# Containers for shared tiles and semaphores: a plain class in place of SimpleNamespace, with explicit attribute unpacking in the norm, front and attention helpers

A Trainium2 kernel in raw Bass, reviewed for correctness before it was run.

## The reference

~~~python
import numpy as np
import jax
import jax.numpy as jnp
def _softmax(x, axis=-1):
    return jax.nn.softmax(x, axis=axis)
def _gelu(x):
    return jax.nn.gelu(x, approximate=True)
def _silu(x):
    return jax.nn.silu(x)
def _sigmoid(x):
    return jax.nn.sigmoid(x)
def _layernorm(x, axis=-1, eps=1e-05):
    m = jnp.mean(x, axis=axis, keepdims=True)
    v = jnp.var(x, axis=axis, keepdims=True)
    return (x - m) / jnp.sqrt(v + eps)
def _scatter_add(tgt, idx, src, axis=0):
    return tgt.at[idx].add(src)
def _segment_sum(src, seg, n):
    return jax.ops.segment_sum(src, seg, n)
kernel_name = 'mk_adj_resnorm_d4_adj_r2_5aefa1'
def setup_inputs(seed: int=0):
    np.random.seed(seed)
    _w = jnp.asarray
    def _rec_inputs():
        import jax
        import jax.numpy as jnp
        _gk = jax.random.key(seed)
        x = 7.22e-05 + 1 * jax.random.normal(jax.random.fold_in(_gk, 1), (64, 128, 256), jnp.float32)
        _w = (1.0 + jnp.arange(128, dtype=jnp.float32)) ** (-0.5)
        _w = _w / _w.mean()
        _pij = jnp.clip(0.03125 * _w[:, None] * _w[None, :], 0.0, 1.0)
        _a = jax.random.uniform(jax.random.fold_in(_gk, 2), (64, 128, 128)) < _pij
        _a = jnp.logical_or(_a, jnp.swapaxes(_a, -1, -2))
        _a = jnp.logical_or(_a, jnp.eye(128, dtype=bool))
        _af = _a.astype(jnp.float32)
        _af = _af * jax.random.uniform(jax.random.fold_in(_gk, 3), (64, 128, 128), jnp.float32, 0.05, 1)
        adj = _af
        return (x, adj)
    x, adj = _rec_inputs()
    def _L0_gnn_setup():
        import jax, jax.numpy as jnp
        import numpy as np
        EPS_LN = 1e-05
        def hypergraph_conv(x, adj, W, b):
            N, C, _ = adj.shape
            H = (adj != 0).astype(x.dtype)
            w = adj.reshape(N, -1)[:, :C]
            xw = jnp.einsum('ncd,hd->nch', x, W)
            Dn = jnp.einsum('nce,ne->nc', H, w)
            Dn = jnp.where(Dn > 0, 1.0 / Dn, 0.0)
            Be = H.sum(axis=1)
            Be = jnp.where(Be > 0, 1.0 / Be, 0.0)
            m = Be[:, :, None] * jnp.einsum('nce,nch->neh', H, xw)
            out = Dn[:, :, None] * jnp.einsum('nce,neh->nch', H, m)
            return out + b
        def layer_norm(x, g, b):
            mu = jnp.mean(x, axis=-1, keepdims=True)
            var = jnp.var(x, axis=-1, keepdims=True)
            return (x - mu) * jax.lax.rsqrt(var + EPS_LN) * g + b
        key = jax.random.key(seed)
        ks = jax.random.split(key, 4)
        N, C, Din, Dh, Dout = (16, 512, 256, 512, 256)
        x = jax.random.normal(ks[0], (N, C, Din), dtype=jnp.float32)
        adj = jax.random.uniform(ks[1], (N, C, C), dtype=jnp.float32, minval=0.1, maxval=1.0)
        W1 = jax.random.normal(ks[2], (Dh, Din), dtype=jnp.float32) * (1.0 / np.sqrt(Din))
        b1 = jnp.zeros((Dh,), dtype=jnp.float32)
        gamma = jnp.ones((Dh,), dtype=jnp.float32)
        beta = jnp.zeros((Dh,), dtype=jnp.float32)
        W2 = jax.random.normal(ks[3], (Dout, Dh), dtype=jnp.float32) * (1.0 / np.sqrt(Dh))
        b2 = jnp.zeros((Dout,), dtype=jnp.float32)
        return {'x': x, 'adj': adj, 'W1': W1, 'b1': b1, 'gamma': gamma, 'beta': beta, 'W2': W2, 'b2': b2}
    _L0_gnn_all = _L0_gnn_setup()
    _L0_gnn_in = {k: v for k, v in _L0_gnn_all.items() if k in ('W1', 'b1', 'gamma', 'beta', 'W2', 'b2')}
    del _L0_gnn_all
    def _L1_gnn_setup():
        import jax, jax.numpy as jnp
        import numpy as np
        IN_DIM = 256
        ATT_DIM = 64
        B, N = (4, 2048)
        key = jax.random.key(seed)
        k1, k2, k3, k4 = jax.random.split(key, 4)
        x = jax.random.normal(k1, (B, N, IN_DIM), dtype=jnp.float32)
        adj_matrix = (jax.random.uniform(k2, (B, N, N)) < 0.05).astype(jnp.float32)
        W_qk = jax.random.normal(k3, (2 * ATT_DIM, IN_DIM), dtype=jnp.float32) / np.sqrt(IN_DIM)
        W_v = jax.random.normal(k4, (IN_DIM, IN_DIM), dtype=jnp.float32) / np.sqrt(IN_DIM)
        return {'x': x, 'adj_matrix': adj_matrix, 'W_qk': W_qk, 'W_v': W_v}
    _L1_gnn_all = _L1_gnn_setup()
    _L1_gnn_in = {k: v for k, v in _L1_gnn_all.items() if k in ('W_qk', 'W_v')}
    del _L1_gnn_all
    def _L2_gnn_setup():
        import jax, jax.numpy as jnp
        import numpy as np
        B, N, DIN, DOUT, K = (4, 1024, 256, 256, 3)
        key = jax.random.key(seed)
        ks = jax.random.split(key, 8)
        X = jax.random.normal(ks[0], (B, N, DIN), dtype=jnp.float32)
        A = jax.random.uniform(ks[1], (B, N, N), dtype=jnp.float32)
        Wv = jax.random.normal(ks[2], (DIN, DOUT), dtype=jnp.float32) * 0.02
        bv = jax.random.normal(ks[3], (DOUT,), dtype=jnp.float32) * 0.02
        aw = jax.random.normal(ks[4], (2 * DOUT, 1), dtype=jnp.float32) * 0.05
        ab = jax.random.normal(ks[5], (1,), dtype=jnp.float32) * 0.05
        Wk = jax.random.normal(ks[6], (K, DIN, DOUT), dtype=jnp.float32) * 0.02
        bk = jax.random.normal(ks[7], (K, DOUT), dtype=jnp.float32) * 0.02
        return {'X': X, 'A': A, 'Wv': Wv, 'bv': bv, 'aw': aw, 'ab': ab, 'Wk': Wk, 'bk': bk}
    _L2_gnn_all = _L2_gnn_setup()
    _L2_gnn_in = {k: v for k, v in _L2_gnn_all.items() if k in ('Wv', 'bv', 'aw', 'ab', 'Wk', 'bk')}
    del _L2_gnn_all
    def _L3_gnn_setup():
        import jax, jax.numpy as jnp
        import numpy as np
        B, N, D_IN, D_OUT = (4, 2048, 256, 256)
        key = jax.random.key(seed)
        k1, k2, k3, k4 = jax.random.split(key, 4)
        x = jax.random.normal(k1, (B, N, D_IN), dtype=jnp.float32)
        A_shape = jax.random.uniform(k2, (B, N, N), dtype=jnp.float32)
        w = jax.random.normal(k3, (D_IN, D_OUT), dtype=jnp.float32)
        a = jax.random.normal(k4, (D_OUT,), dtype=jnp.float32)
        return {'x': x, 'A_shape': A_shape, 'w': w, 'a': a}
    _L3_gnn_all = _L3_gnn_setup()
    _L3_gnn_in = {k: v for k, v in _L3_gnn_all.items() if k in ('w', 'a')}
    del _L3_gnn_all
    return {'x': x, 'adj': adj, 'L0_gnn_W1': _L0_gnn_in['W1'], 'L0_gnn_b1': _L0_gnn_in['b1'], 'L0_gnn_gamma': _L0_gnn_in['gamma'], 'L0_gnn_beta': _L0_gnn_in['beta'], 'L0_gnn_W2': _L0_gnn_in['W2'], 'L0_gnn_b2': _L0_gnn_in['b2'], 'L1_gnn_W_qk': _L1_gnn_in['W_qk'], 'L1_gnn_W_v': _L1_gnn_in['W_v'], 'L2_gnn_Wv': _L2_gnn_in['Wv'], 'L2_gnn_bv': _L2_gnn_in['bv'], 'L2_gnn_aw': _L2_gnn_in['aw'], 'L2_gnn_ab': _L2_gnn_in['ab'], 'L2_gnn_Wk': _L2_gnn_in['Wk'], 'L2_gnn_bk': _L2_gnn_in['bk'], 'L3_gnn_w': _L3_gnn_in['w'], 'L3_gnn_a': _L3_gnn_in['a']}
def reference(x, adj, L0_gnn_W1, L0_gnn_b1, L0_gnn_gamma, L0_gnn_beta, L0_gnn_W2, L0_gnn_b2, L1_gnn_W_qk, L1_gnn_W_v, L2_gnn_Wv, L2_gnn_bv, L2_gnn_aw, L2_gnn_ab, L2_gnn_Wk, L2_gnn_bk, L3_gnn_w, L3_gnn_a):
    import jax
    import jax.numpy as jnp
    def _L0_gnn_ref(x, adj, W1, b1, gamma, beta, W2, b2):
        import jax, jax.numpy as jnp
        import numpy as np
        EPS_LN = 1e-05
        def hypergraph_conv(x, adj, W, b):
            N, C, _ = adj.shape
            H = (adj != 0).astype(x.dtype)
            w = adj.reshape(N, -1)[:, :C]
            xw = jnp.einsum('ncd,hd->nch', x, W)
            Dn = jnp.einsum('nce,ne->nc', H, w)
            Dn = jnp.where(Dn > 0, 1.0 / Dn, 0.0)
            Be = H.sum(axis=1)
            Be = jnp.where(Be > 0, 1.0 / Be, 0.0)
            m = Be[:, :, None] * jnp.einsum('nce,nch->neh', H, xw)
            out = Dn[:, :, None] * jnp.einsum('nce,neh->nch', H, m)
            return out + b
        def layer_norm(x, g, b):
            mu = jnp.mean(x, axis=-1, keepdims=True)
            var = jnp.var(x, axis=-1, keepdims=True)
            return (x - mu) * jax.lax.rsqrt(var + EPS_LN) * g + b
        h = jax.nn.relu(hypergraph_conv(x, adj, W1, b1))
        h = layer_norm(h, gamma, beta)
        y = hypergraph_conv(h, adj, W2, b2)
        return y + x
    def _L1_gnn_ref(x, adj_matrix, W_qk, W_v):
        import jax, jax.numpy as jnp
        import numpy as np
        IN_DIM = 256
        ATT_DIM = 64
        B, N = (4, 2048)
        qk = jnp.einsum('bnd,ed->bne', x, W_qk)
        q, k = jnp.split(qk, 2, axis=-1)
        v = jnp.einsum('bnd,ed->bne', x, W_v)
        inv_scale = 1.0 / ATT_DIM ** 0.5
        scores = jnp.einsum('bnd,bmd->bnm', q, k) * inv_scale
        w = jnp.sum(scores * adj_matrix, axis=-1, keepdims=True)
        w = jax.nn.softmax(w, axis=1)
        return w * v
    def _L2_gnn_ref(X, A, Wv, bv, aw, ab, Wk, bk):
        import jax, jax.numpy as jnp
        import numpy as np
        B, N, DIN, DOUT, K = (4, 1024, 256, 256, 3)
        d = Wv.shape[1]
        Xw = X @ Wv + bv
        sj = Xw @ aw[:d, 0]
        si = Xw @ aw[d:, 0]
        e = jax.nn.leaky_relu(sj[:, None, :] + si[:, :, None] + ab[0], negative_slope=0.2)
        alpha_matrix = A * jnp.exp(e)
        transition = alpha_matrix / (jnp.sum(alpha_matrix, axis=-1, keepdims=True) + 1e-12)
        H = jnp.zeros(X.shape[:-1] + (d,), dtype=X.dtype)
        Xk = X
        for k in range(Wk.shape[0]):
            H = H + Xk @ Wk[k] + bk[k]
            Xk = jnp.einsum('bij,bjd->bid', transition, Xk)
        return jax.nn.relu(H)
    def _L3_gnn_ref(x, A_shape, w, a):
        import jax, jax.numpy as jnp
        import numpy as np
        B, N, D_IN, D_OUT = (4, 2048, 256, 256)
        y = x @ w
        s = y @ a
        A = s[..., :, None] + s[..., None, :]
        A = jnp.tanh(A / 8.0) * 8.0
        A = jnp.where(A >= 0, A, 0.1 * A)
        A = jnp.exp(A) * A_shape
        A = A / jnp.sum(A, axis=-1, keepdims=True)
        A = A * jnp.sum(A_shape, axis=-1, keepdims=True)
        out = A @ x @ w
        return out
    x = _layernorm(x + _L0_gnn_ref(x, adj, L0_gnn_W1, L0_gnn_b1, L0_gnn_gamma, L0_gnn_beta, L0_gnn_W2, L0_gnn_b2), axis=-1)
    x = _layernorm(x + _L1_gnn_ref(x, adj, L1_gnn_W_qk, L1_gnn_W_v), axis=-1)
    x = _layernorm(x + _L2_gnn_ref(x, adj, L2_gnn_Wv, L2_gnn_bv, L2_gnn_aw, L2_gnn_ab, L2_gnn_Wk, L2_gnn_bk), axis=-1)
    x = _layernorm(x + _L3_gnn_ref(x, adj, L3_gnn_w, L3_gnn_a), axis=-1)
    return x
_drawn_inputs = setup_inputs
def setup_inputs(seed=0):
    import zlib
    import numpy as np
    out = dict(_drawn_inputs(seed))
    spreads = {'L0_gnn_b1': (0.0, 0.1),
     'L0_gnn_gamma': (1.0, 0.2),
     'L0_gnn_beta': (0.0, 0.1),
     'L0_gnn_b2': (0.0, 0.1)}
    factors = {'L2_gnn_bv': 29.306}
    for name, (base, spread) in spreads.items():
        noise = np.random.default_rng([zlib.crc32(name.encode()), seed]).standard_normal(out[name].shape)
        drawn = base * np.exp(spread * noise) if base else spread * noise
        out[name] = jnp.asarray(drawn.astype(out[name].dtype))
    for name, factor in factors.items():
        out[name] = (out[name] * factor).astype(out[name].dtype)
    return out
~~~

## The kernel before

This version passed the check below.

Parts that the change does not touch are left out, as marked.

~~~python
import numpy as np
import concourse.bass as bass
from concourse import mybir
from contextlib import ExitStack
from types import SimpleNamespace
F32 = mybir.dt.float32
F16 = mybir.dt.float16
ALU = mybir.AluOpType
ACT = mybir.ActivationFunctionType
AX = mybir.AxisListType
GRAPHS, N, D, H = 64, 128, 256, 512
GP = 4
G = GRAPHS // GP
C = GP * N
DT = D // 128
HT = H // 128
QK = 64
EPS = 1e-5
W_SCALE = 64.0
WK_SCALE = 256.0
W3_SCALE = 16.0
CNT_SCALE = 128.0
def upto(g, per, k):
    return g * per + k
def xcols(g):
    return bass.ds(g * (GP * D), GP * D)
def gcols(g, j):
    return bass.ds(g * (GP * D) + j * D, D)
def acols(g):
    return bass.ds(g * C, C)
def over_groups(eng, step, lead, lag):
    first = 4 if lag else 2
    for g in range(-lead, first):
        step(g, g % 2, lambda k, g=g: 0 <= g + k < G)
    with eng.Fori(first // 2, G // 2 - 1) as pair:
        step(pair * 2, 0, lambda k: True)
        step(pair * 2 + 1, 1, lambda k: True)
    for g in range(G - 2, G + lag):
        step(g, g % 2, lambda k, g=g: 0 <= g + k < G)
def reused(g, back=2):
    return not isinstance(g, int) or g >= back
def triple(nc, out, lhs, rhs, start=True, stop=True, **kw):
    nc.tensor.matmul(out, lhs[0], rhs[1], start=start, stop=False, **kw)
    nc.tensor.matmul(out, lhs[1], rhs[0], start=False, stop=False, **kw)
    return nc.tensor.matmul(out, lhs[0], rhs[0], start=False, stop=stop, **kw)
def build(nc, x, adj, W1, b1, gamma, beta, W2, b2, W_qk, W_v, Wv, bv, aw, ab, Wk, bk, w3, a3, out,
          layers=4):
    ctx = ExitStack()
    with ctx:
        def sb(name, shape, dt=F32):
            return ctx.enter_context(nc.sbuf_tensor(name, shape, dt))
        def halves(name, shape):
            return [sb(f"{name}_{s}", shape, F16) for s in ("hi", "lo")]
        K = SimpleNamespace()
        K.bank = [ctx.enter_context(nc.psum_tensor(f"bank{i}", [128, 512], F32)) for i in range(8)]
        K.x = sb("x_resident", [128, GRAPHS * D])
        K.at = sb("adjT_resident", [128, GRAPHS * N])
        K.asum = sb("adj_row_sums", [128, GRAPHS])
        K.ident = sb("ident", [128, 128])
        K.ident16 = sb("ident16", [128, 128], F16)
        K.ones = sb("ones", [128, 128])
        K.ones16 = sb("ones16", [128, 128], F16)
        K.minus_half, K.quarter, K.inv_d, K.eps, K.eps_quarter = (
            sb(name, [128, GP]) for name in ("minus_half", "quarter", "inv_d", "eps", "eps_quarter"))
        K.w1 = halves("W1T", [128, DT, H])
        K.w2 = halves("W2T", [128, HT, D + 1])
        K.qkv = halves("qkvT", [128, DT, 2 * QK + D])
        K.wk = halves("Wk", [128, DT, 3 * D + 2])
        K.w3 = halves("w3", [128, DT, D + 1])
        K.b1 = sb("b1_col", [128, HT])
        K.w2beta = sb("W2beta_rows", [128, D])
        K.edge_bias = sb("edge_bias", [128, 1])
        K.b2row = sb("b2_parts", [128, D], F16)
        K.bkrow = sb("bk_parts", [128, D], F16)
        K.xd = x.rearrange("g n d -> n g d")
        K.ad = adj.rearrange("g n e -> n g e")
        K.od = out.rearrange("g n d -> n g d")
        setup(nc, K, W1, b1, gamma, beta, W2, b2, W_qk, W_v, Wv, bv, aw, ab, Wk, bk, w3, a3)
        layer0(nc, K)
        if layers >= 2:
            layer1(nc, K)
        if layers >= 3:
            layer2(nc, K)
        if layers >= 4:
            layer3(nc, K)
        else:
            with nc.semaphore("out_done") as out_done, nc.Block() as block:
                @block.sync
                def _(sp):
                    sp.dma_start(K.od, K.x[:, :].rearrange("p (g d) -> p g d", g=GRAPHS)).then_inc(out_done, 16)
                    sp.wait_ge(out_done, 16)
def setup(nc, K, W1, b1, gamma, beta, W2, b2, W_qk, W_v, Wv, bv, aw, ab, Wk, bk, w3, a3):
    ctx = ExitStack()
    with ctx:
        def sb(name, shape, dt=F32):
            return ctx.enter_context(nc.sbuf_tensor(name, shape, dt))
        def sem(name):
            return ctx.enter_context(nc.semaphore(name))
        w1n, w2n = sb("w1n", [128, HT, D]), sb("w2n", [128, DT, H])
        wqn, wvn = sb("wqn", [128, D]), sb("wvn", [128, DT, D])
        gam, bet = sb("gam", [128, HT]), sb("bet", [128, HT])
        b2n, bkn = sb("b2n", [128, D]), sb("bkn", [128, 3, D])
        l2v, l2k = sb("l2v", [128, DT, D]), sb("l2k", [128, 3, DT, D])
# ... lines 104 to 236 left out
def layer0(nc, K):
    ctx = ExitStack()
    with ctx:
        def sb(name, shape, dt=F32):
            return ctx.enter_context(nc.sbuf_tensor(name, shape, dt))
        def sem(name):
            return ctx.enter_context(nc.semaphore(name))
        def halves(name, shape):
            return [sb(f"{name}_{s}", shape, F16) for s in ("hi", "lo")]
        bank = K.bank
        b_adj, b_gram = bank[0], bank[1]
# ... lines 248 to 266 left out
        L = norm(nc, ctx, "l0")
# ... lines 268 to 271 left out
        deg_ps, gram_ps, dinv_ok, dbc_ps, dbc_sb, pf_ok, p_hi, p_lo = map(
            sem, ("deg_ps", "gram_ps", "dinv_ok", "dbc_ps", "dbc_sb", "pf_ok", "p_hi", "p_lo"))
        x_hi, x_lo, px_ps, px_hi, px_lo = map(sem, ("x_hi", "x_lo", "px_ps", "px_hi", "px_lo"))
        hid_ps, hf_ok, h_hi, h_sq, h_lo, hq_half, hqs_ok = map(
            sem, ("hid_ps", "hf_ok", "h_hi", "h_sq", "h_lo", "hq_half", "hqs_ok"))
# ... lines 277 to 280 left out
        with nc.Block() as block:
            @block.sync
            def _(sp):
                def load(g, p, has):
                    if has(0):
# ... lines 286 to 289 left out
                        if reused(g):
                            sp.wait_ge(x_lo, upto(g - 2, 1, 1))
                        sp.dma_start(K.x[:, xcols(g)].rearrange("p (g d) -> p g d", g=GP),
                                     K.xd[:, gs, :]).then_inc(x_in[p], 16)
                over_groups(sp, load, 0, 0)
            @block.tensor
            def _(pe):
# ... lines 297 to 336 left out
                def mix_x(g, p):
                    pe.wait_ge(x_hi, upto(g, 1, 1))
                    pe.wait_ge(x_lo, upto(g, 1, 1))
                    pe.wait_ge(p_hi, upto(g, 1, 1))
                    pe.wait_ge(p_lo, upto(g, 1, 1))
                    for d in range(DT):
                        if reused(g, 2):
                            pe.wait_ge(L.pre_ok, upto(g - 2, 2, d + 1))
                        elif g == 1:
                            pe.wait_ge(px_lo, upto(0, 2, d + 1))
# ... lines 347 to 364 left out
                def mix_z(g, p, last):
                    for i in range(2):
# ... lines 367 to 369 left out
                        else:
                            pe.wait_ge(L.pre_ok, upto(g - 1, 2, i + 1))
                        for jj in range(2):
                            j = 2 * i + jj
# ... lines 374 to 402 left out
            def _(act):
# ... lines 404 to 417 left out
                def step(g, p, has):
# ... lines 419 to 425 left out
                    if has(1):
# ... lines 427 to 429 left out
                        act.activation(xs[q][0][:], K.x[:, xcols(g + 1)].rearrange("p (g d) -> p g d", g=GP),
                                       ACT.Copy).then_inc(x_hi, 1)
                    if has(0):
                        hidden(g, 2)
# ... lines 434 to 472 left out
            def _(dve):
# ... lines 474 to 544 left out
                def layer_out(g):
                    for i in range(2):
                        dve.wait_ge(y_ps, upto(g, 2, i + 1))
                        if reused(g, 1):
                            dve.wait_ge(L.x_new, upto(g - 1, GP, GP))
                        dve.scalar_tensor_tensor(L.pre[:, 2 * i:2 * i + 2, :].rearrange("p a b -> p (a b)"),
                                                 b_mix[i][:], 0.5, K.x[:, bass.ds(g * (GP * D) + i * 2 * D, 2 * D)],
                                                 ALU.mult, ALU.add).then_inc(L.pre_ok, 1)
                    norm_rows(L, dve, g, 2)
                def hidden_norm(g):
# ... lines 555 to 582 left out
                        hidden_low(g, 3)
                    if has(1):
                        operator(g + 1, q)
                        operator_low(g + 1, q)
                    if has(-1):
                        layer_out(g - 1)
                        norm_shift(L, dve, g - 1)
                    if has(1):
                        mixed_low(g + 1, q)
                    if has(0):
                        hidden_norm(g)
                        normalise(g)
                over_groups(dve, step, 1, 1)
            @block.gpsimd
            def _(pool):
                def step(g, p, has):
                    q = 1 - p
                    if has(1):
                        pool.wait_ge(x_hi, upto(g + 1, 1, 1))
                        if reused(g + 1):
                            pool.wait_ge(px_ps, upto(g - 1, 2, 2))
                        pool.tensor_tensor(xs[q][1][:], K.x[:, xcols(g + 1)].rearrange("p (g d) -> p g d", g=GP),
                                           xs[q][0][:], ALU.subtract).then_inc(x_lo, 1)
                    if has(0):
                        for i in range(2):
                            pool.wait_ge(h_sq, upto(g, HT, 2 * i + 2))
                            if reused(g, 1):
                                pool.wait_ge(hqs_ok, upto(g - 1, 1, 1))
                            pool.tensor_tensor(hq2[:, i, :], hq[:, 2 * i, :], hq[:, 2 * i + 1, :],
                                               ALU.add).then_inc(hq_half, 1)
                        pool.wait_ge(hq_half, upto(g, 2, 2))
                        if reused(g, 1):
                            pool.wait_ge(z_ps, upto(g - 1, GP, GP))
                        pool.tensor_tensor(hqs[:], hq2[:, 0, :], hq2[:, 1, :], ALU.add).then_inc(hqs_ok, 1)
                    if has(-1):
                        norm_power(K, L, pool, g - 1, K.eps_quarter)
                    if has(0):
                        pool.wait_ge(zvar_ok, upto(g, 3, 3))
                        if reused(g, 1):
                            pool.wait_ge(zn_ok, upto(g - 1, GP, GP))
                        pool.tensor_tensor(zrs[:], zvar[:], K.minus_half[:], ALU.pow).then_inc(zrs_ok, 1)
                        for j in range(GP):
                            pool.wait_ge(z_hi, upto(g, GP, j + 1))
                            if reused(g, 1):
                                pool.wait_ge(y_ps, upto(g - 1, 2, 2))
                            pool.tensor_tensor(zs[1][:, j, :], zn[:, j, :], zs[0][:, j, :],
                                               ALU.subtract).then_inc(z_lo, 1)
                over_groups(pool, step, 1, 1)
def norm(nc, ctx, tag):
    tiles = {name: ctx.enter_context(nc.sbuf_tensor(f"{tag}_{name}", [128, *cols], F32))
             for name, cols in (("pre", [GP, D]), ("st", [GP, 6]), ("msum", [GP]), ("mdiff", [GP]), ("m2", [GP]),
                                ("dd", [GP]), ("ddn", [GP]), ("var", [GP]), ("varn", [GP]), ("veps", [GP]),
                                ("rstd", [GP]), ("nmr", [GP]))}
    sems = {name: ctx.enter_context(nc.semaphore(f"{tag}_{name}"))
            for name in ("pre_ok", "st_ok", "agg", "rstd_ok", "nmr_ok", "x_new")}
    return SimpleNamespace(**tiles, **sems)
def norm_rows(L, dve, g, per=GP):
    for j in range(GP):
        if j % (GP // per) == 0:
            dve.wait_ge(L.pre_ok, upto(g, per, j // (GP // per) + 1))
        if j == 0 and reused(g, 1):
            dve.wait_ge(L.agg, upto(g - 1, 8, 8))
        dve.bn_stats(L.st[:, j, :], L.pre[:, j, :]).then_inc(L.st_ok, 1)
def norm_power(K, L, pool, g, eps):
    pool.wait_ge(L.st_ok, upto(g, GP, GP))
    if reused(g, 1):
        pool.wait_ge(L.nmr_ok, upto(g - 1, 1, 1))
    pool.tensor_tensor(L.msum[:], L.st[:, :, 1], L.st[:, :, 4], ALU.add).then_inc(L.agg, 1)
    pool.tensor_tensor(L.mdiff[:], L.st[:, :, 1], L.st[:, :, 4], ALU.subtract).then_inc(L.agg, 1)
    pool.tensor_tensor(L.m2[:], L.st[:, :, 2], L.st[:, :, 5], ALU.add).then_inc(L.agg, 1)
    pool.wait_ge(L.agg, upto(g, 8, 2))
    pool.tensor_tensor(L.dd[:], L.mdiff[:], L.mdiff[:], ALU.mult).then_inc(L.agg, 1)
    pool.wait_ge(L.agg, upto(g, 8, 4))
    pool.tensor_tensor(L.ddn[:], L.dd[:], K.quarter[:], ALU.mult).then_inc(L.agg, 1)
    pool.tensor_tensor(L.var[:], L.m2[:], K.inv_d[:], ALU.mult).then_inc(L.agg, 1)
    pool.wait_ge(L.agg, upto(g, 8, 6))
    pool.tensor_tensor(L.varn[:], L.var[:], L.ddn[:], ALU.add).then_inc(L.agg, 1)
    pool.wait_ge(L.agg, upto(g, 8, 7))
    pool.tensor_tensor(L.veps[:], L.varn[:], eps[:], ALU.add).then_inc(L.agg, 1)
    pool.wait_ge(L.agg, upto(g, 8, 8))
    if reused(g, 1):
        pool.wait_ge(L.x_new, upto(g - 1, GP, GP))
    pool.tensor_tensor(L.rstd[:], L.veps[:], K.minus_half[:], ALU.pow).then_inc(L.rstd_ok, 1)
def norm_shift(L, dve, g):
    dve.wait_ge(L.rstd_ok, upto(g, 1, 1))
    if reused(g, 1):
        dve.wait_ge(L.x_new, upto(g - 1, GP, GP))
    dve.scalar_tensor_tensor(L.nmr[:], L.msum[:], -0.5, L.rstd[:], ALU.mult, ALU.mult).then_inc(L.nmr_ok, 1)
def norm_apply(K, L, act, g):
    act.wait_ge(L.nmr_ok, upto(g, 1, 1))
    for j in range(GP):
        act.activation(K.x[:, gcols(g, j)], L.pre[:, j, :], ACT.Identity,
                       bias=L.nmr[:, j:j + 1], scale=L.rstd[:, j:j + 1]).then_inc(L.x_new, 1)
def front(nc, K, ctx, tag):
    F = SimpleNamespace(**{name: ctx.enter_context(nc.semaphore(f"{tag}_{name}"))
                           for name in ("x_hi", "x_lo", "xT_ps", "xT_sb")})
    F.xs = [[ctx.enter_context(nc.sbuf_tensor(f"{tag}_x{p}_{s}", [128, GP, D], F16)) for s in ("hi", "lo")]
            for p in range(2)]
    F.xT = [[ctx.enter_context(nc.sbuf_tensor(f"{tag}_xT{p}_{s}", [128, DT, C], F16)) for s in ("hi", "lo")]
            for p in range(2)]
    return F
def x_high(K, F, act, g, p):
    if reused(g):
        act.wait_ge(F.xT_ps, upto(g - 2, 2, 2))
    act.activation(F.xs[p][0][:], K.x[:, xcols(g)].rearrange("p (g d) -> p g d", g=GP),
                   ACT.Copy).then_inc(F.x_hi, 1)
def x_low(K, F, pool, g, p):
    pool.wait_ge(F.x_hi, upto(g, 1, 1))
    if reused(g):
        pool.wait_ge(F.xT_ps, upto(g - 2, 2, 2))
    pool.tensor_tensor(F.xs[p][1][:], K.x[:, xcols(g)].rearrange("p (g d) -> p g d", g=GP),
                       F.xs[p][0][:], ALU.subtract).then_inc(F.x_lo, 1)
def transpose_x(K, F, pe, g, p, banks):
    for s, ready in ((0, F.x_hi), (1, F.x_lo)):
        pe.wait_ge(ready, upto(g, 1, 1))
        if reused(g, 1):
            pe.wait_ge(F.xT_sb, upto(g - 1, 2, s + 1))
        o = banks[s][:].bitcast(F16)
        for d in range(DT):
            for j in range(GP):
                m = pe.transpose(o[:, d * C + j * N:d * C + (j + 1) * N],
                                 F.xs[p][s][:, j, d * 128:(d + 1) * 128], K.ident16[:])
        m.then_inc(F.xT_ps, 1)
def copy_xT(K, F, dve, g, p, banks, s, readers):
    dve.wait_ge(F.xT_ps, upto(g, 2, s + 1))
    if reused(g):
        dve.wait_ge(readers[0], upto(g - 2, readers[1], readers[1]))
    dve.tensor_copy(F.xT[p][s][:].rearrange("p d c -> p (d c)"), banks[s][:].bitcast(F16)).then_inc(F.xT_sb, 1)
def layer1(nc, K):
    ctx = ExitStack()
    with ctx:
        def sb(name, shape, dt=F32):
            return ctx.enter_context(nc.sbuf_tensor(f"l1_{name}", shape, dt))
        def sem(name):
            return ctx.enter_context(nc.semaphore(f"l1_{name}"))
        bank = K.bank
        b_xT, b_qkv, b_ak, b_sm = bank[0:2], bank[2:6], bank[6], bank[7]
        F, L = front(nc, K, ctx, "l1"), norm(nc, ctx, "l1")
        qkv = [sb(f"qkv{p}", [128, GP, 2 * QK + D]) for p in range(2)]
        ks = [sb("k_hi", [128, GP, QK + 1], F16), sb("k_lo", [128, GP, QK + 1], F16)]
        ats = [[sb(f"adjT{p}_{s}", [128, C], F16) for s in ("hi", "lo")] for p in range(2)]
        qa, w = sb("qa", [128, GP, QK]), sb("w", [128, GP])
        wmax, wneg, wexp, wsum = sb("wmax", [GP, 1]), sb("wneg", [GP, 1]), sb("wexp", [GP, N]), sb("wsum", [GP, 1])
        wsc, wrec, wn, wgt = sb("wsc", [GP, 1]), sb("wrec", [GP, 1]), sb("wn", [GP, N]), sb("wgt", [128, GP])
        qkv_ps, qkv_sb, k_hi, k_lo, a_hi, a_lo, k_one, ak_ps = map(
# ... lines 728 to 731 left out
        SC = 1.0 / (W_SCALE * W_SCALE * QK ** 0.5)
        with nc.Block() as block:
            @block.tensor
            def _(pe):
                def project(g, p, j):
                    if j == 0:
                        pe.wait_ge(F.xT_sb, upto(g, 2, 2))
                    if reused(g, 1):
                        pe.wait_ge(qkv_sb, upto(g - 1, GP, j + 1))
# ... lines 741 to 785 left out
            def _(act):
                def step(g, p, has):
# ... lines 788 to 790 left out
                    if has(0):
# ... lines 792 to 794 left out
                        for j in range(GP):
                            act.wait_ge(qkv_ps, upto(g, GP, j + 1))
                            if reused(g):
                                act.wait_ge(L.pre_ok, upto(g - 2, GP, j + 1))
                            act.activation(qkv[p][:, j, :], b_qkv[j][:, 0:2 * QK + D],
                                           ACT.Copy).then_inc(qkv_sb, 1)
# ... lines 801 to 814 left out
            def _(dve):
                def residual(g, p):
                    dve.wait_ge(wB_ps, upto(g, 1, 1))
                    if reused(g, 1):
                        dve.wait_ge(L.pre_ok, upto(g - 1, GP, GP))
                        dve.wait_ge(L.x_new, upto(g - 1, GP, GP))
                    dve.tensor_copy(wgt[:], b_sm[:, N:N + GP]).then_inc(wgt_ok, 1)
                    dve.wait_ge(wgt_ok, upto(g, 1, 1))
                    for j in range(GP):
                        dve.scalar_tensor_tensor(L.pre[:, j, :], qkv[p][:, j, 2 * QK:], wgt[:, j:j + 1],
                                                 K.x[:, gcols(g, j)], ALU.mult, ALU.add).then_inc(L.pre_ok, 1)
                def scores(g, p):
                    dve.wait_ge(ak_ps, upto(g, 1, 1))
# ... lines 828 to 845 left out
                    dve.wait_ge(wexp_ok, upto(g, 1, 1))
                    dve.tensor_scalar(wsc[:], wsum[:], W_SCALE, None, ALU.mult).then_inc(wrec_ok, 1)
                    dve.wait_ge(wrec_ok, upto(g, 2, 1))
                    dve.reciprocal(wrec[:], wsc[:]).then_inc(wrec_ok, 1)
                    dve.wait_ge(wrec_ok, upto(g, 2, 2))
                    if reused(g, 1):
                        dve.wait_ge(wB_ps, upto(g - 1, 1, 1))
                    dve.tensor_scalar(wn[:], wexp[:], wrec[:], None, ALU.mult).then_inc(wn_ok, 1)
                dve.memset(ks[0][:, :, QK:QK + 1], 1.0).then_inc(k_one, 1)
                dve.memset(ks[1][:, :, QK:QK + 1], 0.0).then_inc(k_one, 1)
                def step(g, p, has):
                    q = 1 - p
                    if has(-2):
                        residual(g - 2, p)
                    if has(-1):
                        scores(g - 1, q)
                    if has(1):
                        copy_xT(K, F, dve, g + 1, q, b_xT, 0, (qkv_ps, GP))
                    if has(-1):
                        maximum(g - 1)
                    if has(1):
                        copy_xT(K, F, dve, g + 1, q, b_xT, 1, (qkv_ps, GP))
                    if has(-1):
                        softmax(g - 1)
                    if has(-2):
                        norm_rows(L, dve, g - 2)
                        norm_shift(L, dve, g - 2)
                over_groups(dve, step, 1, 2)
            @block.gpsimd
            def _(pool):
                def step(g, p, has):
                    if has(2):
                        x_low(K, F, pool, g + 2, p)
                    if has(0):
                        pool.wait_ge(a_hi, upto(g, 1, 1))
                        if reused(g):
                            pool.wait_ge(ak_ps, upto(g - 2, 1, 1))
                        pool.tensor_tensor(ats[p][1][:], K.at[:, acols(g)], ats[p][0][:],
                                           ALU.subtract).then_inc(a_lo, 1)
                    if has(-2):
                        norm_power(K, L, pool, g - 2, K.eps)
                    if has(0):
                        pool.wait_ge(k_hi, upto(g, 1, 1))
                        if reused(g, 1):
                            pool.wait_ge(ak_ps, upto(g - 1, 1, 1))
                        pool.tensor_tensor(ks[1][:, :, 0:QK], qkv[p][:, :, QK:2 * QK], ks[0][:, :, 0:QK],
                                           ALU.subtract).then_inc(k_lo, 1)
                over_groups(pool, step, 2, 2)
def attention_front(nc, K, ctx, tag, width):
    S = SimpleNamespace(**{name: ctx.enter_context(nc.semaphore(f"{tag}_{name}"))
                           for name in ("s_ps", "s_hi", "s_lo", "s_bias", "sj_ps", "t_ok", "e_ok", "u_ok")})
    S.s = [ctx.enter_context(nc.sbuf_tensor(f"{tag}_s_{s}", [128, GP], F16)) for s in ("hi", "lo")]
    S.bias = ctx.enter_context(nc.sbuf_tensor(f"{tag}_bias", [128, GP], F32))
    S.t = ctx.enter_context(nc.sbuf_tensor(f"{tag}_t", [128, C], F32))
    S.lr = ctx.enter_context(nc.sbuf_tensor(f"{tag}_lr", [128, C], F32))
    S.e = ctx.enter_context(nc.sbuf_tensor(f"{tag}_e", [128, C], F32))
    S.u = ctx.enter_context(nc.sbuf_tensor(f"{tag}_u", [128, C], F32))
    S.width = width
    return S
def node_scores(nc, K, F, S, pe, g, p, b, weights, column):
    pe.wait_ge(F.xT_sb, upto(g, 2, 2))
    if reused(g, 1):
        pe.wait_ge(S.s_lo, upto(g - 1, 1, 1))
        pe.wait_ge(S.s_bias, upto(g - 1, 1, 1))
    for j in range(GP):
        for d in range(DT):
            m = triple(nc, b[:, j * S.width:(j + 1) * S.width], [s[:, d, j * N:(j + 1) * N] for s in F.xT[p]],
                       [w[:, d, column:column + S.width] for w in weights], start=d == 0, stop=d == DT - 1)
    m.then_inc(S.s_ps, 1)
def split_scores(S, dve, g, b):
    dve.wait_ge(S.s_ps, upto(g, 1, 1))
    if reused(g, 1):
        dve.wait_ge(S.sj_ps, upto(g - 1, 1, 1))
    sj = b[:, 0:GP * S.width].rearrange("p (g s) -> p g s", g=GP)[:, :, 0]
    dve.tensor_copy(S.s[0][:], sj).then_inc(S.s_hi, 1)
    dve.wait_ge(S.s_hi, upto(g, 1, 1))
    dve.tensor_tensor(S.s[1][:], sj, S.s[0][:], ALU.subtract).then_inc(S.s_lo, 1)
def spread_scores(nc, K, S, pe, g, b, free, per):
    pe.wait_ge(S.s_lo, upto(g, 1, 1))
    if reused(g, 1):
        pe.wait_ge(free, upto(g - 1, per, per))
    for j in range(GP):
        for s in (1, 0):
            m = pe.matmul(b[:, j * N:(j + 1) * N], S.s[s][:, j:j + 1].to_broadcast([128, 128]),
                          K.ident16[:], start=s == 1, stop=s == 0)
    m.then_inc(S.sj_ps, 1)
def layer2(nc, K):
    ctx = ExitStack()
    with ctx:
        def sb(name, shape, dt=F32):
            return ctx.enter_context(nc.sbuf_tensor(f"l2_{name}", shape, dt))
        def sem(name):
            return ctx.enter_context(nc.semaphore(f"l2_{name}"))
        bank = K.bank
        b_xT, b_far, b_near, b_s, b_t = bank[0:2], bank[2], bank[3:6], bank[6], bank[7]
        F, L, S = front(nc, K, ctx, "l2"), norm(nc, ctx, "l2"), attention_front(nc, K, ctx, "l2", 2)
        adjn = [sb(f"adj{p}", [128, GP, N]) for p in range(2)]
        rsum, reps, rinv = sb("rsum", [128, GP]), sb("reps", [128, GP]), sb("rinv", [128, GP])
        tf = sb("tf", [128, C])
        ts = [sb("T_hi", [128, C], F16), sb("T_lo", [128, C], F16)]
# ... lines 946 to 956 left out
        with nc.Block() as block:
            @block.sync
            def _(sp):
                def load(g, p, has):
                    if has(0):
                        if reused(g):
                            sp.wait_ge(S.u_ok, upto(g - 2, 1, 1))
                        sp.dma_start(adjn[p][:], K.ad[:, bass.ds(g * GP, GP), :]).then_inc(adj_in[p], 16)
                over_groups(sp, load, 0, 0)
            @block.tensor
            def _(pe):
                def project(g, p, j, n):
                    if j == 0:
                        pe.wait_ge(F.xT_sb, upto(g, 2, 2))
                    if j >= 1 or reused(g, 1):
                        pe.wait_ge(far_lo, upto(g, GP, j))
# ... lines 973 to 996 left out
                def transpose_T(g):
                    pe.wait_ge(t_hi, upto(g, 1, 1))
                    pe.wait_ge(t_lo, upto(g, 1, 1))
                    pe.wait_ge(S.t_ok, upto(g, GP, GP))
                    o = b_t[:].bitcast(F16)
                    for s in range(2):
# ... lines 1003 to 1034 left out
            def _(act):
                def logits(g):
                    act.wait_ge(S.sj_ps, upto(g, 1, 1))
                    act.wait_ge(S.s_bias, upto(g, 1, 1))
                    if reused(g, 1):
                        act.wait_ge(lr_ok, upto(g - 1, 1, 1))
                    for j in range(GP):
                        act.activation(S.t[:, j * N:(j + 1) * N], b_t[:, j * N:(j + 1) * N], ACT.Identity,
                                       bias=S.bias[:, j:j + 1], scale=1.0 / WK_SCALE).then_inc(S.t_ok, 1)
                def far_high(g, j):
                    act.wait_ge(far_ps, upto(g, GP, j + 1))
# ... lines 1046 to 1053 left out
                def relu(g, j, n):
                    act.wait_ge(out_ps, upto(g, GP, j + 1))
                    if reused(g, 1):
                        act.wait_ge(L.pre_ok, upto(g - 1, GP, j + 1))
                    act.activation(hr[:, j, :], b_near[n][:, D:2 * D], ACT.Relu,
                                   scale=1.0 / WK_SCALE).then_inc(hr_ok, 1)
                def step(g, p, has):
# ... lines 1061 to 1071 left out
                    if has(1):
                        act.wait_ge(lr_ok, upto(g + 1, 1, 1))
                        if reused(g + 1, 1):
                            act.wait_ge(S.u_ok, upto(g, 1, 1))
                        act.activation(S.e[:], S.lr[:], ACT.Exp).then_inc(S.e_ok, 1)
                    if has(0):
                        mid_high(g, 1, 1)
# ... lines 1079 to 1096 left out
            def _(dve):
# ... lines 1098 to 1108 left out
                def residual(g, j):
                    dve.wait_ge(hr_ok, upto(g, GP, j + 1))
                    if reused(g, 1):
                        dve.wait_ge(L.x_new, upto(g - 1, GP, GP))
                    dve.tensor_tensor(L.pre[:, j, :], hr[:, j, :], K.x[:, gcols(g, j)],
                                      ALU.add).then_inc(L.pre_ok, 1)
                def scores(g):
                    split_scores(S, dve, g, b_s)
                    if reused(g, 1):
                        dve.wait_ge(S.t_ok, upto(g - 1, GP, GP))
                    si = b_s[:, 0:2 * GP].rearrange("p (g s) -> p g s", g=GP)[:, :, 1]
                    dve.tensor_scalar(S.bias[:], si, 1.0 / WK_SCALE, K.edge_bias[:], ALU.mult,
                                      ALU.add).then_inc(S.s_bias, 1)
                def leaky(g):
                    dve.wait_ge(S.t_ok, upto(g, GP, GP))
                    if reused(g, 1):
                        dve.wait_ge(S.e_ok, upto(g - 1, 1, 1))
                    dve.scalar_tensor_tensor(S.lr[:], S.t[:], 0.2, S.t[:], ALU.mult, ALU.max).then_inc(lr_ok, 1)
                def transition(g, p):
                    dve.wait_ge(S.e_ok, upto(g, 1, 1))
                    dve.wait_ge(adj_in[p], 8 * (g - p) + 16)
                    if reused(g, 1):
                        dve.wait_ge(tf_ok, upto(g - 1, 1, 1))
                    dve.tensor_tensor(S.u[:], S.e[:], adjn[p][:].rearrange("p g n -> p (g n)"),
                                      ALU.mult).then_inc(S.u_ok, 1)
                    dve.wait_ge(S.u_ok, upto(g, 1, 1))
                    u = S.u[:].rearrange("p (g n) -> p g n", g=GP)
                    dve.tensor_reduce(rsum[:], u, AX.X, ALU.add).then_inc(rsum_ok, 1)
# ... lines 1137 to 1198 left out
def layer3(nc, K):
    ctx = ExitStack()
    with ctx:
        def sb(name, shape, dt=F32):
            return ctx.enter_context(nc.sbuf_tensor(f"l3_{name}", shape, dt))
        def sem(name):
            return ctx.enter_context(nc.semaphore(f"l3_{name}"))
        bank = K.bank
        b_xT, b_s, b_t, b_xw, b_out = bank[0:2], bank[2], bank[3], bank[4:6], bank[6:8]
        F, L, S = front(nc, K, ctx, "l3"), norm(nc, ctx, "l3"), attention_front(nc, K, ctx, "l3", 1)
# ... lines 1209 to 1215 left out
        with nc.Block() as block:
            @block.sync
            def _(sp):
                def store(g, p, has):
                    if has(0):
                        sp.wait_ge(L.x_new, upto(g, GP, GP))
                        sp.dma_start(K.od[:, bass.ds(g * GP, GP), :], res[p][:]).then_inc(stored_p[p], 16)
                over_groups(sp, store, 0, 0)
# ... lines 1224 to 1226 left out
            def _(pe):
# ... lines 1228 to 1235 left out
                def aggregate(g, p, j):
# ... lines 1237 to 1243 left out
                    if j >= 2 or reused(g, 1):
                        pe.wait_ge(L.pre_ok, upto(g, GP, j - 1))
                    triple(nc, b_out[j % 2][:, 0:D + 1], [s[:, j * N:(j + 1) * N] for s in us[p]],
                           [s[:, j, :] for s in xw]).then_inc(out_ps, 1)
                def step(g, p, has):
# ... lines 1249 to 1260 left out
                    if has(1):
                        spread_scores(nc, K, S, pe, g + 1, b_t, S.t_ok, GP)
                    if has(0):
                        aggregate(g, p, 1)
# ... lines 1265 to 1268 left out
            def _(act):
# ... lines 1270 to 1274 left out
                def step(g, p, has):
# ... lines 1276 to 1281 left out
                    if has(-1):
                        act.wait_ge(L.nmr_ok, upto(g - 1, 1, 1))
                        if reused(g - 1):
                            act.wait_ge(stored_p[q], 8 * ((g - 1) - q))
                        for j in range(GP):
                            act.activation(res[q][:, j, :], L.pre[:, j, :], ACT.Identity,
                                           bias=L.nmr[:, j:j + 1], scale=L.rstd[:, j:j + 1]).then_inc(L.x_new, 1)
                    if has(1):
                        act.wait_ge(S.sj_ps, upto(g + 1, 1, 1))
                        act.wait_ge(S.s_bias, upto(g + 1, 1, 1))
                        if reused(g + 1, 1):
                            act.wait_ge(lr_ok, upto(g, 1, 1))
                        for j in range(GP):
                            act.activation(S.t[:, j * N:(j + 1) * N], b_t[:, j * N:(j + 1) * N], ACT.Tanh,
                                           bias=S.bias[:, j:j + 1], scale=0.125).then_inc(S.t_ok, 1)
                        act.wait_ge(lr_ok, upto(g + 1, 1, 1))
                        if reused(g + 1, 1):
                            act.wait_ge(S.u_ok, upto(g, 1, 1))
                        act.activation(S.e[:], S.lr[:], ACT.Exp, scale=8.0).then_inc(S.e_ok, 1)
                        act.wait_ge(S.u_ok, upto(g + 1, 1, 1))
                        if reused(g + 1):
                            act.wait_ge(out_ps, upto(g - 1, GP, GP))
# ... lines 1304 to 1306 left out
            def _(dve):
# ... lines 1308 to 1313 left out
                def scores(g):
                    split_scores(S, dve, g, b_s)
                    if reused(g, 1):
                        dve.wait_ge(S.t_ok, upto(g - 1, GP, GP))
                    dve.tensor_scalar(S.bias[:], b_s[:, 0:GP], 0.125, None, ALU.mult).then_inc(S.s_bias, 1)
                def weights(g):
                    dve.wait_ge(S.t_ok, upto(g, GP, GP))
                    if reused(g, 1):
                        dve.wait_ge(S.e_ok, upto(g - 1, 1, 1))
                    dve.scalar_tensor_tensor(S.lr[:], S.t[:], 0.1, S.t[:], ALU.mult, ALU.max).then_inc(lr_ok, 1)
                    dve.wait_ge(S.e_ok, upto(g, 1, 1))
                    if reused(g, 1):
                        dve.wait_ge(u_hi, upto(g - 1, 1, 1))
                        dve.wait_ge(u_lo, upto(g - 1, 1, 1))
                    dve.tensor_tensor(S.u[:], S.e[:], K.at[:, acols(g)], ALU.mult).then_inc(S.u_ok, 1)
                def residual(g, j):
                    dve.wait_ge(out_ps, upto(g, GP, j + 1))
# ... lines 1331 to 1337 left out
                    if reused(g, 1):
                        dve.wait_ge(L.x_new, upto(g - 1, GP, GP))
                    dve.scalar_tensor_tensor(L.pre[:, j, :], b[:, 0:D], rfac[:, j:j + 1], K.x[:, gcols(g, j)],
                                             ALU.mult, ALU.add).then_inc(L.pre_ok, 1)
                dve.memset(xw[0][:, :, D:D + 1], 1.0).then_inc(one_ok, 1)
                dve.memset(xw[1][:, :, D:D + 1], 0.0).then_inc(one_ok, 1)
# ... lines 1344 to 1382 left out
_INS = ['x', 'adj', 'L0_gnn_W1', 'L0_gnn_b1', 'L0_gnn_gamma', 'L0_gnn_beta', 'L0_gnn_W2', 'L0_gnn_b2',
        'L1_gnn_W_qk', 'L1_gnn_W_v', 'L2_gnn_Wv', 'L2_gnn_bv', 'L2_gnn_aw', 'L2_gnn_ab', 'L2_gnn_Wk',
        'L2_gnn_bk', 'L3_gnn_w', 'L3_gnn_a']
def kernel(**inputs):
    import concourse.bacc as bacc
    from concourse.bass_utils import run_bass_kernel_spmd
    nc = bacc.Bacc("TRN2", target_bir_lowering=False, num_devices=1)
    arrays, args = {}, []
    for name in _INS:
        a = np.ascontiguousarray(inputs[name])
        arrays[f"in_{name}"] = a
        args.append(nc.dram_tensor(f"in_{name}", a.shape, mybir.dt.from_np(a.dtype), kind="ExternalInput").ap())
    out = nc.dram_tensor("out", (GRAPHS, N, D), F32, kind="ExternalOutput").ap()
    build(nc, *args, out)
    r = run_bass_kernel_spmd(nc, [arrays], core_ids=[0])
    return r.results[0]["out"]
~~~

## The change

The kernel keeps groups of SBUF tiles and semaphores in small attribute holders: `K` for the whole build, `L` for the layer norm, `F` for the split-and-transpose front, and `S` for the attention front. This change replaces `SimpleNamespace` with a local `Parts` class and spells out each attribute on the left of an unpacking assignment instead of building it from a dictionary. Shapes, names, dtypes and allocation order are meant to stay the same, so the instruction stream should not change.

~~~diff
--- before.py
+++ after.py
@@ -1,9 +1,8 @@
 import numpy as np
 import concourse.bass as bass
 from concourse import mybir
 from contextlib import ExitStack
-from types import SimpleNamespace
 F32 = mybir.dt.float32
 F16 = mybir.dt.float16
 ALU = mybir.AluOpType
 ACT = mybir.ActivationFunctionType
@@ -19,8 +18,10 @@
 W_SCALE = 64.0
 WK_SCALE = 256.0
 W3_SCALE = 16.0
 CNT_SCALE = 128.0
+class Parts:
+    pass
 def upto(g, per, k):
     return g * per + k
 def xcols(g):
     return bass.ds(g * (GP * D), GP * D)
@@ -50,9 +51,9 @@
         def sb(name, shape, dt=F32):
             return ctx.enter_context(nc.sbuf_tensor(name, shape, dt))
         def halves(name, shape):
             return [sb(f"{name}_{s}", shape, F16) for s in ("hi", "lo")]
-        K = SimpleNamespace()
+        K = Parts()
         K.bank = [ctx.enter_context(nc.psum_tensor(f"bank{i}", [128, 512], F32)) for i in range(8)]
         K.x = sb("x_resident", [128, GRAPHS * D])
         K.at = sb("adjT_resident", [128, GRAPHS * N])
         K.asum = sb("adj_row_sums", [128, GRAPHS])
@@ -628,15 +629,18 @@
                             pool.tensor_tensor(zs[1][:, j, :], zn[:, j, :], zs[0][:, j, :],
                                                ALU.subtract).then_inc(z_lo, 1)
                 over_groups(pool, step, 1, 1)
 def norm(nc, ctx, tag):
-    tiles = {name: ctx.enter_context(nc.sbuf_tensor(f"{tag}_{name}", [128, *cols], F32))
-             for name, cols in (("pre", [GP, D]), ("st", [GP, 6]), ("msum", [GP]), ("mdiff", [GP]), ("m2", [GP]),
-                                ("dd", [GP]), ("ddn", [GP]), ("var", [GP]), ("varn", [GP]), ("veps", [GP]),
-                                ("rstd", [GP]), ("nmr", [GP]))}
-    sems = {name: ctx.enter_context(nc.semaphore(f"{tag}_{name}"))
-            for name in ("pre_ok", "st_ok", "agg", "rstd_ok", "nmr_ok", "x_new")}
-    return SimpleNamespace(**tiles, **sems)
+    L = Parts()
+    L.pre, L.st = (ctx.enter_context(nc.sbuf_tensor(f"{tag}_{name}", [128, GP, cols], F32))
+                   for name, cols in (("pre", D), ("st", 6)))
+    L.msum, L.mdiff, L.m2, L.dd, L.ddn, L.var, L.varn, L.veps, L.rstd, L.nmr = (
+        ctx.enter_context(nc.sbuf_tensor(f"{tag}_{name}", [128, GP], F32))
+        for name in ("msum", "mdiff", "m2", "dd", "ddn", "var", "varn", "veps", "rstd", "nmr"))
+    L.pre_ok, L.st_ok, L.agg, L.rstd_ok, L.nmr_ok, L.x_new = (
+        ctx.enter_context(nc.semaphore(f"{tag}_{name}"))
+        for name in ("pre_ok", "st_ok", "agg", "rstd_ok", "nmr_ok", "x_new"))
+    return L
 def norm_rows(L, dve, g, per=GP):
     for j in range(GP):
         if j % (GP // per) == 0:
             dve.wait_ge(L.pre_ok, upto(g, per, j // (GP // per) + 1))
@@ -673,10 +677,11 @@
     for j in range(GP):
         act.activation(K.x[:, gcols(g, j)], L.pre[:, j, :], ACT.Identity,
                        bias=L.nmr[:, j:j + 1], scale=L.rstd[:, j:j + 1]).then_inc(L.x_new, 1)
 def front(nc, K, ctx, tag):
-    F = SimpleNamespace(**{name: ctx.enter_context(nc.semaphore(f"{tag}_{name}"))
-                           for name in ("x_hi", "x_lo", "xT_ps", "xT_sb")})
+    F = Parts()
+    F.x_hi, F.x_lo, F.xT_ps, F.xT_sb = (ctx.enter_context(nc.semaphore(f"{tag}_{name}"))
+                                        for name in ("x_hi", "x_lo", "xT_ps", "xT_sb"))
     F.xs = [[ctx.enter_context(nc.sbuf_tensor(f"{tag}_x{p}_{s}", [128, GP, D], F16)) for s in ("hi", "lo")]
             for p in range(2)]
     F.xT = [[ctx.enter_context(nc.sbuf_tensor(f"{tag}_xT{p}_{s}", [128, DT, C], F16)) for s in ("hi", "lo")]
             for p in range(2)]
@@ -891,10 +896,12 @@
                         pool.tensor_tensor(ks[1][:, :, 0:QK], qkv[p][:, :, QK:2 * QK], ks[0][:, :, 0:QK],
                                            ALU.subtract).then_inc(k_lo, 1)
                 over_groups(pool, step, 2, 2)
 def attention_front(nc, K, ctx, tag, width):
-    S = SimpleNamespace(**{name: ctx.enter_context(nc.semaphore(f"{tag}_{name}"))
-                           for name in ("s_ps", "s_hi", "s_lo", "s_bias", "sj_ps", "t_ok", "e_ok", "u_ok")})
+    S = Parts()
+    S.s_ps, S.s_hi, S.s_lo, S.s_bias, S.sj_ps, S.t_ok, S.e_ok, S.u_ok = (
+        ctx.enter_context(nc.semaphore(f"{tag}_{name}"))
+        for name in ("s_ps", "s_hi", "s_lo", "s_bias", "sj_ps", "t_ok", "e_ok", "u_ok"))
     S.s = [ctx.enter_context(nc.sbuf_tensor(f"{tag}_s_{s}", [128, GP], F16)) for s in ("hi", "lo")]
     S.bias = ctx.enter_context(nc.sbuf_tensor(f"{tag}_bias", [128, GP], F32))
     S.t = ctx.enter_context(nc.sbuf_tensor(f"{tag}_t", [128, C], F32))
     S.lr = ctx.enter_context(nc.sbuf_tensor(f"{tag}_lr", [128, C], F32))
~~~

## The check

The check is the build for the chip, then a run in the instruction-level simulator with its race detector on. The run must end, and the outputs must be finite and agree with the reference within bounds. The ways it can end:

A. it passes
B. a data race: two accesses to the same memory (SBUF, PSUM or DRAM) that nothing orders, a PSUM bank conflict among them
C. a semaphore race: a wait that different increments can meet, or an increment or clear that is not ordered with a wait and can change what the wait sees
D. deadlock or hang: instructions wait on each other for ever, whether the build finds the cycle, the simulator stops, or the run times out
E. NaN or inf turns up in an output or on the way
F. wrong values: finite, but they differ from the reference by more than the check allows
G. a read of memory that was never written or still holds another tile's data, or an access out of bounds
H. the build refuses the kernel: no space, an operand or instruction that the hardware rules do not allow, or a check of the builder such as low-precision accumulation
I. the chip stops the program with an error

## The review, before the run

No engine body is edited. The change can matter only through what each attribute is bound to, the order and size of allocations, and whether the Python still runs.

**Positional binding, the main risk.** The dictionaries bound by key, while the new code binds by position. A swapped pair would exchange two semaphores or two tiles without any complaint. Each list was compared item by item.
- Norm tiles: `L.pre, L.st` takes `("pre", D), ("st", 6)`.
- Norm small tiles: ten targets, `msum, mdiff, m2, dd, ddn, var, varn, veps, rstd, nmr`, against ten strings in the same order.
- Norm semaphores: six targets, `pre_ok, st_ok, agg, rstd_ok, nmr_ok, x_new`, against six strings in the same order.
- Front: `x_hi, x_lo, xT_ps, xT_sb`, four against four, same order.
- Attention front: `s_ps, s_hi, s_lo, s_bias, sj_ps, t_ok, e_ok, u_ok`, eight against eight, same order. `S.bias` (tile) and `S.s_bias` (semaphore) stay distinct.

A count mismatch would raise at unpacking, and there is none.

**Shapes.** `pre` was `[128, *[GP, D]]` = [128, 4, 256] and is now `[128, GP, cols]` with cols = 256. `st` was [128, 4, 6] and still is, so `L.st[:, :, 1]` through `L.st[:, :, 5]` stay in range. The ten small tiles are [128, 4] in both versions. All are F32.

**Allocation order and space.** Norm still allocates `pre`, `st`, the ten small tiles, then the six semaphores. A generator is consumed left to right at the unpacking, so the sequence of `enter_context` calls is the same. Front still takes its semaphores before `xs` and `xT`, and attention front before `S.s`. Per partition, norm uses 4096 + 96 + 10 × 16 bytes before any padding, the same as before. SBUF addresses, semaphore numbers and release order on the `ExitStack` are therefore unchanged. The tensor name strings `f"{tag}_{name}"` are also unchanged, so no name collision is new.

**Lifetime.** The context managers are entered on `ctx`, not on the generator. Exhausting the generator frees nothing early.

**Semaphore counts.** These follow from unchanged helper bodies.
- `agg` receives msum, mdiff, m2, dd, ddn, var, varn, veps, which is 8 per group. The waits use `upto(g, 8, 2/4/6/7/8)`, and the reuse wait in `norm_rows` is `upto(g - 1, 8, 8)`.
- `st_ok` rises by 4 per group against `upto(g, GP, GP)`.
- `rstd_ok` and `nmr_ok` rise by 1.
- `x_new` rises by 4, in `norm_apply` and in layer 3's store path.
- `xT_ps` rises by 2 per group, one for each half, against `upto(g, 2, s + 1)`.

Each semaphore name still denotes its own object, so these sums hold as they did in the version that passed.

**PSUM, DMA and numerics.** `K.bank` is assigned by an unchanged line on the new `K`. No bank assignment, matmul flag, DMA, dtype or constant changes. No tile gains a read before its first write.

**Python validity.** `Parts` is defined at module level before any use. An empty class takes arbitrary attributes, including the multi-target assignment `K.minus_half, K.quarter, ... = (...)`. Every attribute read in the visible code is still assigned: `S.width`, `S.t`, `S.lr`, `S.e`, `S.u`, `F.xs` and `F.xT` sit in unchanged lines.

**Least trusted place.** The import of `SimpleNamespace` is removed, so a use in an elided region would raise `NameError` at build. All four visible uses (`build`, `norm`, `front`, `attention_front`) are converted. The visible code around the elided spans takes tiles from `sb`/`halves`, semaphores from `sem`, and its holders from these helpers. A fifth use is unlikely.

With bindings, order, sizes and names equal, the emitted program should match the one that passed.

Chances: A 97%, B 0.5%, C 0.4%, D 0.4%, E 0.1%, F 0.3%, G 0.2%, H 1%, I 0.1%.

Forecast: A.

## The result

The version passed the check.

## Why

The edit touches only Python containers. No engine body, wait, increment, operand or constant changes, so the version holds if each attribute still denotes its own object of the right shape and dtype, the allocations come in the same order, and no removed name is still used.

**Binding.** Each unpacking pairs targets with names one for one: two and ten tiles and six semaphores in `norm`, four semaphores in `front`, eight in `attention_front`. A missing or extra target would raise an unpacking error in Python. A repeated target, such as `L.var` twice, would keep the count but leave another attribute unset, and its first use would raise an attribute error.

**Order within a list.** The six semaphores of `norm` are alike, and so are its ten [128, GP] tiles. Exchanging two names among them would only relabel objects, because every access, wait and increment goes through the attribute.

The pair that carries a shape is different: `for name, cols in (("pre", D), ("st", 6))`. Exchanging its two entries would give `L.pre` six columns where the kernel writes 256, as in `L.pre[:, j, :]` against `K.x[:, gcols(g, j)]`.

**Shapes.** The old `[128, *cols]` received `[GP, D]`, `[GP, 6]` or `[GP]`. The new code writes `[128, GP, cols]` for the first two and `[128, GP]` for the rest. These are [128, 4, 256], [128, 4, 6] and [128, 4], as before. Losing `GP` from the new form would leave `L.st[:, :, 1]` with one index too many.

**Order and lifetime.** A generator unpacked into targets runs its body left to right, so `enter_context` is called in the old sequence. The objects live on `ctx`, so the end of the generator releases nothing. Had the unpacking been put off until after the blocks were traced, the attributes would not have existed when the engines asked for them.

**Separate holders.** `L = Parts()`, `F = Parts()` and `S = Parts()` each make a fresh instance per call, and `K = Parts()` makes one for the build.

**Counts.** With names bound as before, the sums stand. For example, `agg` gains eight per group in `norm_power`: three increments before the wait for 2, the fourth before the wait for 4, the fifth and sixth before the wait for 6, then the seventh and the eighth. `norm_rows` waits for `upto(g - 1, 8, 8)` before it writes `L.st` again.

**The removed import.** A surviving `SimpleNamespace` on an executed path would raise a name error at build. The check passed, so none was executed.

The pass does not show that the two emitted programs are identical. That rests on reading the code; no comparison of the two instruction streams is shown (not run).

## On a chip

The change adds no instruction, so by the code it opens no new question for the chip, but no chip run is shown for either version (not run). For the kernel as a whole, the simulator leaves numeric agreement on hardware open: the Trainium skill's "ScalarE: Activation LUTs" measures exp off by up to 165 ULP on trn2, and nothing shown compares that with the simulator's values.

## The review in hindsight

The forecast was right. The deciding step was the comparison of every target list with its name list, together with the remark that a generator "is consumed left to right at the unpacking", which fixes the allocation order.

One argument was overstated. The review put first that "A swapped pair would exchange two semaphores or two tiles without any complaint." For the semaphores, and for the ten equal [128, GP] tiles, such an exchange is a consistent relabelling. Every use goes through the attribute, so the program would behave the same under different labels. Only the pair `("pre", D), ("st", 6)` carries a shape that position could spoil, and the review checked that pair.

Its phrase "layer 3's store path" for the `x_new` increments is right but loose. They come from the scalar engine's `act.activation(res[q][:, j, :], ...)`, which fills the tile that the sync engine's `store` waits for and sends out.

Naming the removed import as the least trusted place was sound. It was the plainest risk that left-out lines could still hold, and the passing build closes it for the executed paths.

## What to carry to other kernels

When a change only rebuilds the containers that hold tiles and semaphores, check four things: the count of targets against names, the shape given to each tile, the order of allocation, and the scope that owns each object's lifetime. Order within a list matters where the entries differ, for example in shape or dtype; among identical fresh objects whose every use goes through the new attribute, an exchange only relabels them. When an import is removed, look for its remaining uses on every path that the build executes.
